# A change to a kernel

A Trainium2 kernel in raw Bass. Each change is traced through the code before it is run; then its result is given, and at the end why.

## The inputs

From the reference program:

~~~python
kernel_name = 'mk_xattn_ffn_d1_seqx_r8_e0f634'
~~~

The reference program's inputs, by name, type and shape:

~~~text
x: float32 [128, 64, 128]
ctx_1024: float32 [128, 64, 128]
mask_BxS2_bf0: bool [128, 64]
L0_xattn_Wq: float32 [128, 1024]
L0_xattn_Wk: float32 [128, 1024]
L0_xattn_Wv: float32 [128, 1024]
L0_xattn_Wo: float32 [1024, 128]
L0_xattn_bo: float32 [128]
L0_ffn_w_gate: float32 [512, 128]
L0_ffn_w_up: float32 [512, 128]
L0_ffn_w_down: float32 [128, 512]
~~~

## The kernel

This version passes the check below. Parts that the changes do not touch are left out, as marked.

~~~python
import math
from contextlib import ExitStack
import numpy as np
import concourse.bass as bass
from concourse import mybir
F32 = mybir.dt.float32
F32R = mybir.dt.float32r
BF16 = mybir.dt.bfloat16
U8 = mybir.dt.uint8
ALU = mybir.AluOpType
ACT = mybir.ActivationFunctionType
AX = mybir.AxisListType.X
P = 128
FLT_MAX = float(np.finfo(np.float32).max)
ROUND = 1.5 * 2.0**23
EPS_LN = 1e-5
EPS_Q = 1e-5
QMAX = 127.0
def build(nc, x, ctx, mask, wq, wk, wv, wo, bo, w_gate, w_up, w_down, ident, causal, chooser, out):
    B, S, D = x.shape
    INNER = wq.shape[1]
    DH = 64
    H = INNER // DH
    HP = H // 2
    F = w_gate.shape[0]
    FB = F // P
    PAIRS = B * S // P
    GP = 4
    GROUPS = PAIRS // GP
    BODY = 2 * GP
    BODIES = PAIRS // BODY
    BANK = 512
    SCALE = DH ** -0.5
    assert D == P and 2 * S == P and H == 16 and PAIRS % BODY == 0 and F == BANK
    tok = lambda a: a.rearrange("b s d -> (b s) d").rearrange("(g q p) d -> g p q d", q=GP, p=P)
    x_g, ctx_g, out_g = tok(x), tok(ctx), tok(out)
    with ExitStack() as es:
        sb = lambda name, shape, dt=F32: es.enter_context(nc.sbuf_tensor(name, shape, dt))
        sem = lambda name: es.enter_context(nc.semaphore(name))
        ps = lambda name, n: es.enter_context(nc.psum_tensor(name, [P, n * BANK], F32))
        ps_s = ps("ps_s", 2)
        ps_kv = ps("ps_kv", 2)
        ps_a = ps("ps_a", 1)
        ps_b = ps("ps_b", 1)
        ps_g = ps("ps_g", 1)
        ps_u = ps("ps_u", 1)
        id_sb = sb("id_sb", [P, P])
        causal_sb = sb("causal_sb", [P, S])
        bo_sb = sb("bo_sb", [P, D])
        m_hi = sb("m_hi", [P, 2, HP, D], F32R)
        m_lo = sb("m_lo", [P, 2, HP, D], F32R)
        n_sb = sb("n_sb", [P, 2, HP, D])
        wg_t = sb("wg_t", [P, F], BF16)
        wu_t = sb("wu_t", [P, F], BF16)
        wd_t = sb("wd_t", [P, FB, D], BF16)
        ws = sb("ws", [P, 3])
        ws_rec = sb("ws_rec", [P, 3])
        ws_half = sb("ws_half", [P, 1])
        neg_half = sb("neg_half", [P, 1])
        neg_round = sb("neg_round", [P, 1])
        bias_sb = sb("bias_sb", [P, PAIRS, S])
        ctx_in = [sb(f"ctx_in{i}", [P, GP, D]) for i in range(2)]
        x_in = [sb(f"x_in{i}", [P, GP, D]) for i in range(2)]
        x_res = [sb(f"x_res{i}", [P, GP, D]) for i in range(2)]
        xn = [sb(f"xn{i}", [P, GP, D]) for i in range(2)]
        ctx_t = [sb(f"ctx_t{i}", [P, GP * P]) for i in range(2)]
        xn_t = [sb(f"xn_t{i}", [P, GP * P]) for i in range(2)]
        ct_hi = sb("ct_hi", [P, GP * P], F32R)
        ct_lo = sb("ct_lo", [P, GP * P], F32R)
        kp = [sb(f"kp{i}", [P, H, GP * P]) for i in range(2)]
        x1 = [sb(f"x1_{i}", [P, GP, D]) for i in range(2)]
        vp = [sb(f"vp{i}", [P, 2, HP, D]) for i in range(2)]
# ... lines 73 to 94 left out
        w_raw = [cut(0), cut(1), cut(2)]
        w_t = [cut(3 + i).rearrange("p (a d) -> p a d", d=D) for i in range(3)]
        wo_sb = cut(6).rearrange("p (a d) -> p a d", d=D)
        f_raw = kp[0][:, :, :].rearrange("p a b -> p (a b)")[:, 0:3 * F].rearrange("p (w f) -> p w f", w=3)
        tern = [hid, hid_q, gated]
        ones_sb = xn2
        f_sum = row_sum
        mask_u8 = sb("mask_u8", [2, PAIRS * S], U8)
        mask_bf = sb("mask_bf", [2, PAIRS * S], BF16)
        choose_f = sb("choose_f", [2, P])
        choose = sb("choose", [2, P], BF16)
        wqkv_in, wo_in, ffn_in, id_in, mask_in, small_in = (sem(n) for n in (
            "wqkv_in", "wo_in", "ffn_in", "id_in", "mask_in", "small_in"))
        ctx_loaded = [sem(f"ctx_loaded{i}") for i in range(2)]
        x_loaded = [sem(f"x_loaded{i}") for i in range(2)]
        xres_loaded = [sem(f"xres_loaded{i}") for i in range(2)]
        stored = [sem(f"stored{i}") for i in range(2)]
        const_set, absum_done, mean_ready, mean_done, tern_step = (sem(n) for n in (
            "const_set", "absum_done", "mean_ready", "mean_done", "tern_step"))
        wt_ready, wt_act, wt_dve, tern_t, tern_evac = (sem(n) for n in (
            "wt_ready", "wt_act", "wt_dve", "tern_t", "tern_evac"))
        m_ready, m_hi_done, m_lo_done, n_ready, n_done = (sem(n) for n in (
            "m_ready", "m_hi_done", "m_lo_done", "n_ready", "n_done"))
        mask_step, maskrow_ready, bias_done = sem("mask_step"), sem("maskrow_ready"), sem("bias_done")
        ctxt_ready, xnt_ready, k_ready, v_ready, scores_ready = (sem(n) for n in (
            "ctxt_ready", "xnt_ready", "k_ready", "v_ready", "scores_ready"))
        pt_ready, attn_ready, xqt_ready, gate_ready, up_ready, ht_ready, down_ready = (sem(n) for n in (
            "pt_ready", "attn_ready", "xqt_ready", "gate_ready", "up_ready", "ht_ready", "down_ready"))
        ctxt_evac, xnt_evac, k_evac, v_evac, pt_evac, xqt_evac, ht_evac, exp_done, tanh_done = (sem(n) for n in (
            "ctxt_evac", "xnt_evac", "k_evac", "v_evac", "pt_evac", "xqt_evac", "ht_evac", "exp_done", "tanh_done"))
        ctlo_ready, biased, max_done, sum_step, ln1_step, xn_ready = (sem(n) for n in (
            "ctlo_ready", "biased", "max_done", "sum_step", "ln1_step", "xn_ready"))
# ... lines 127 to 131 left out
        def live(it, c, back=0):
            return not isinstance(it, int) or 0 <= BODY * it + c - back < PAIRS
        def group_ahead(it, c, n):
            return not isinstance(it, int) or 2 * it + c // GP + n < GROUPS
        def slots(eng, slot, tail):
            for c in range(BODY):
                slot(0, c)
            with eng.Fori(1, BODIES - 1) as it:
                for c in range(BODY):
                    slot(it, c)
            for c in range(BODY + tail):
                slot(BODIES - 1, c)
        block = es.enter_context(nc.Block())
        @block.sync
        def _(sp):
            sp.dma_start(id_sb[:], ident).then_inc(id_in, 16)
            for w, dst in zip((wq, wk, wv), w_raw):
                sp.dma_start(dst, w).then_inc(wqkv_in, 16)
            for w, t in enumerate((w_gate, w_up)):
                sp.dma_start(f_raw[:, w, :].rearrange("p (a d) -> p a d", d=D),
                             t.rearrange("(a p) d -> p a d", p=P)).then_inc(ffn_in, 16)
            sp.dma_start(f_raw[:, 2, :], w_down).then_inc(ffn_in, 16)
            sp.dma_start(wo_sb, wo.rearrange("(a p) e -> p a e", p=P)).then_inc(wo_in, 16)
            for g in range(2):
                sp.dma_start(x_in[g][:], x_g[g]).then_inc(x_loaded[g], 16)
                sp.dma_start(ctx_in[g][:], ctx_g[g]).then_inc(ctx_loaded[g], 16)
            sp.dma_start(mask_u8[:, :].rearrange("b (p j) -> b p j", j=S),
                         mask.rearrange("(p b) j -> b p j", b=2)).then_inc(mask_in, 16)
            sp.dma_start(causal_sb[:], causal).then_inc(small_in, 16)
            sp.dma_start(choose_f[:], chooser).then_inc(small_in, 16)
            sp.dma_start(bo_sb[:], bo.rearrange("(o d) -> o d", o=1).broadcast_to([P, D])).then_inc(small_in, 16)
            sp.dma_start(x_res[0][:], x_g[0]).then_inc(xres_loaded[0], 16)
            def group(it, par):
                g = 2 * it + par
                dyn = lambda v, k: v[g + k] if isinstance(it, int) else v[bass.ds(g + k, 1)].rearrange(
                    "o p q d -> (o p) q d")
                if group_ahead(it, par * GP, 2):
                    sp.wait_ge(xn_ready, GP * g + GP)
                    sp.dma_start(x_in[par][:], dyn(x_g, 2)).then_inc(x_loaded[par], 16)
                    sp.wait_ge(ctxt_ready, g + 1)
                    sp.dma_start(ctx_in[par][:], dyn(ctx_g, 2)).then_inc(ctx_loaded[par], 16)
                if group_ahead(it, par * GP, 1):
                    if not isinstance(it, int) or g:
                        sp.wait_ge(x1_done, GP * g)
                    sp.dma_start(x_res[1 - par][:], dyn(x_g, 1)).then_inc(xres_loaded[1 - par], 16)
                if not isinstance(it, int) or g:
                    sp.wait_ge(x2_done, GP * g)
                    sp.dma_start(dyn(out_g, -1), x1[1 - par][:]).then_inc(stored[1 - par], 16)
            for par in range(2):
                group(0, par)
            with sp.Fori(1, BODIES - 1) as it:
                for par in range(2):
                    group(it, par)
            for par in range(2):
                group(BODIES - 1, par)
            sp.wait_ge(x2_done, PAIRS)
            sp.dma_start(out_g[GROUPS - 1], x1[1][:]).then_inc(stored[1], 16)
            for i in range(2):
                sp.wait_ge(stored[i], 16 * BODIES)
        @block.tensor
        def _(pe):
# ... lines 193 to 195 left out
            pe.wait_ge(id_in, 16)
            pe.wait_ge(wqkv_in, 48)
            for w in range(3):
                for half in range(2):
                    for k in range(4):
                        a = 4 * half + k
                        t = nc.tensor.transpose(banks[2 * w + half][:, k * P:(k + 1) * P],
                                                w_raw[w][:, a * P:(a + 1) * P], id_sb[:])
                    t.then_inc(wt_ready, 1)
            pe.wait_ge(absum_done, 3)
            pe.wait_ge(const_set, 3)
            mm(ps_g[:, 0:3], ones_sb[:], f_sum[:, 0:3], start=True, stop=True).then_inc(mean_ready, 1)
            for w in range(3):
                pe.wait_ge(tern_step, 3 * w + 3)
                if w == 0:
                    pe.wait_ge(mean_done, 1)
                if w == 2:
                    pe.wait_ge(tern_evac, 1)
                dst = (ps_g, ps_u, ps_g)[w]
                for k in range(4):
                    t = nc.tensor.transpose(dst[:, k * P:(k + 1) * P], tern[w][:, k * P:(k + 1) * P], id_sb[:])
                t.then_inc(tern_t, 1)
            pe.wait_ge(wt_act, 3)
            pe.wait_ge(wt_dve, 3)
            for par in range(2):
                r = slice(DH * par, DH * par + DH)
                for half in range(2):
                    for k in range(4):
                        a = 4 * half + k
                        t = mm(banks[2 * par + half][:, k * P:(k + 1) * P], w_t[1][r, a, :], w_t[0][r, a, :],
                               start=True, stop=True)
                    t.then_inc(m_ready, 1)
            pe.wait_ge(wo_in, 16)
            pe.wait_ge(tern_evac, 3)
            for par in range(2):
                r = slice(DH * par, DH * par + DH)
                for half in range(2):
                    for k in range(4):
                        a = 4 * half + k
                        t = mm(banks[4 + 2 * par + half][:, k * P:(k + 1) * P], w_t[2][r, a, :], wo_sb[r, a, :],
                               start=True, stop=True)
                    t.then_inc(n_ready, 1)
            pe.wait_ge(mask_step, 2)
            for k in range(8):
                if k < 4:
                    pe.wait_ge(m_lo_done, k + 1)
                else:
                    pe.wait_ge(n_done, k - 3)
                mm(banks[k], choose[:], mask_bf[:, k * BANK:(k + 1) * BANK],
                   start=True, stop=True).then_inc(maskrow_ready, 1)
            def transpose_group(par):
                for src, dst, done in ((ctx_in, ps_b, ctxt_ready), (xn, ps_a, xnt_ready)):
                    for k in range(GP):
                        t = nc.tensor.transpose(dst[:, k * P:(k + 1) * P], src[par][:, k, :], id_sb[:])
                    t.then_inc(done, 1)
            def k_unit(h, bank):
                dst = ps_kv[:, bank * BANK:(bank + 1) * BANK]
                hi, lo = m_hi[:, h % 2, h // 2, :], m_lo[:, h % 2, h // 2, :]
                mm(dst, hi, ct_hi[:], start=True, stop=False)
                mm(dst, hi, ct_lo[:], start=False, stop=False)
                mm(dst, lo, ct_hi[:], start=False, stop=True).then_inc(k_ready, 1)
            pe.wait_ge(bias_done, 8)
            pe.wait_ge(ctx_loaded[0], 16)
            pe.wait_ge(xn_ready, GP)
            transpose_group(0)
            pe.wait_ge(ctxt_evac, 2)
            pe.wait_ge(ctlo_ready, 1)
            for h in range(H):
                if h >= 2:
                    pe.wait_ge(k_evac, h - 1)
                k_unit(h, h % 2)
            pe.wait_ge(ctx_loaded[1], 16)
            pe.wait_ge(xn_ready, 2 * GP)
            pe.wait_ge(xnt_evac, 1)
            transpose_group(1)
            def slot(it, c):
                s = BODY * it + c
                g, q, par = 2 * it + c // GP, c % GP, c // GP % 2
                def v_unit(u):
                    b, half = u // 2, u % 2
                    if live(it, c, 1) or u:
                        pe.wait_ge(v_evac, 4 * s + u)
                    for h2 in range(2):
                        t = mm(ps_kv[h2 * S:(h2 + 1) * S, 0:BANK],
                               ctx_t[par][:, q * P + b * S:q * P + b * S + S],
                               n_sb[:, h2, 4 * half:4 * half + 4, :].rearrange("p a e -> p (a e)"),
                               start=True, stop=True)
                    t.then_inc(v_ready, 1)
                def v_and_k(units):
                    for u in units:
                        if live(it, c):
                            v_unit(u)
                            if group_ahead(it, c, 1):
                                if q == 0 and u == 0:
                                    pe.wait_ge(ctlo_ready, g + 2)
                                pe.wait_ge(k_evac, 16 + 4 * s + u)
                                k_unit(4 * q + u, 1)
                if live(it, c):
                    if q == 0:
                        pe.wait_ge(k_evac, 16 * g + 16)
                        pe.wait_ge(xnt_evac, g + 1)
                    if live(it, c, 1):
                        pe.wait_ge(biased, s)
# ... lines 299 to 317 left out
                def prob_transposes(half, dst):
                    for k in range(4):
                        a = 4 * half + k
                        t = nc.tensor.transpose(
                            dst[:, k * P:(k + 1) * P],
                            prob[(c - 1) % 2][:, 2 * a:2 * a + 2, :].rearrange("p h j -> p (h j)"), id_sb[:])
                    t.then_inc(pt_ready, 1)
# ... lines 325 to 337 left out
                v_and_k((0,))
# ... lines 339 to 345 left out
                v_and_k((1,))
                if live(it, c, 1):
                    pe.wait_ge(pt_evac, 2 * s)
                    pe.wait_ge(v_evac, 4 * s)
# ... lines 350 to 356 left out
                v_and_k((2, 3))
                if live(it, c) and q == GP - 1 and group_ahead(it, c, 2):
                    pe.wait_ge(ctx_loaded[par], 16 * (it + 2))
                    pe.wait_ge(xn_ready, GP * g + 3 * GP)
                    pe.wait_ge(x1_done, s)
# ... lines 362 to 364 left out
        def _(act):
# ... lines 366 to 369 left out
            for w in range(3):
                act.wait_ge(wt_ready, 2 * w + 1)
                copy(flat(w_t[w][:, 0:4, :]), banks[2 * w]).then_inc(wt_act, 1)
            for w, dst in enumerate((wg_t[:, :], wu_t[:, :], flat(wd_t[:, :, :]))):
                act.wait_ge(tern_t, w + 1)
                copy(dst, (ps_g, ps_u, ps_g)[w][:, :]).then_inc(tern_evac, 1)
            for k in range(4):
                act.wait_ge(m_ready, k + 1)
                copy(flat(m_hi[:, k // 2, 4 * (k % 2):4 * (k % 2) + 4, :]), banks[k], scale=SCALE).then_inc(m_hi_done, 1)
            for k in range(4):
                act.wait_ge(n_ready, k + 1)
                copy(flat(n_sb[:, k // 2, 4 * (k % 2):4 * (k % 2) + 4, :]), banks[4 + k]).then_inc(n_done, 1)
            def take_group(par, g):
                act.wait_ge(ctxt_ready, g + 1)
                copy(ctx_t[par][:], ps_b[:, :]).then_inc(ctxt_evac, 1)
                copy(ct_hi[:], ps_b[:, :]).then_inc(ctxt_evac, 1)
                act.wait_ge(xnt_ready, g + 1)
                copy(xn_t[par][:], ps_a[:, :]).then_inc(xnt_evac, 1)
            def take_k(par, h, n, bank):
                act.wait_ge(k_ready, n)
                copy(kp[par][:, h, :], ps_kv[:, bank * BANK:(bank + 1) * BANK]).then_inc(k_evac, 1)
            take_group(0, 0)
            for h in range(H):
                take_k(0, h, h + 1, h % 2)
            take_group(1, 1)
            def slot(it, c):
                s = BODY * it + c
                g, q, par = 2 * it + c // GP, c % GP, c // GP % 2
                def take_v(u):
                    if live(it, c):
                        b, half = u // 2, u % 2
                        act.wait_ge(v_ready, 4 * s + u + 1)
                        copy(flat(vp[c % 2][:, b, 4 * half:4 * half + 4, :]), ps_kv[:, 0:BANK]).then_inc(v_evac, 1)
                def take_k_quarter(u):
                    if live(it, c) and group_ahead(it, c, 1):
                        take_k(1 - par, 4 * q + u, 16 + 4 * s + u + 1, 1)
                if live(it, c, 2):
                    act.wait_ge(xqt_ready, s - 1)
                    nc.scalar.activation(xq_t[:], ps_u[:, 0:P], ACT.Identity, bias=neg_round[:]).then_inc(xqt_evac, 1)
                if live(it, c, 3):
                    act.wait_ge(ht_ready, s - 2)
                    nc.scalar.activation(flat(hid_t[:, :, :]), ps_b[:, :], ACT.Identity,
                                         bias=neg_round[:]).then_inc(ht_evac, 1)
                if live(it, c, 1):
                    for half, src in enumerate((ps_a, ps_b)):
                        act.wait_ge(pt_ready, 2 * s - 1 + half)
                        copy(flat(prob_t[:, 4 * half:4 * half + 4, :]), src[:, :]).then_inc(pt_evac, 1)
                if live(it, c, 2):
                    act.wait_ge(gate_ready, s - 1)
                    act.wait_ge(ln2_step, LN2_STEPS * (s - 1))
                    nc.scalar.activation(tanh_sb[:], ps_g[:, :], ACT.Tanh,
                                         scale=g_half[:, (c - 2) % 4:(c - 2) % 4 + 1]).then_inc(tanh_done, 1)
                take_v(0)
                take_k_quarter(0)
                take_v(1)
                if live(it, c):
                    act.wait_ge(shifted, s + 1)
                    nc.scalar.activation(prob[c % 2][:], prob[c % 2][:], ACT.Exp).then_inc(exp_done, 1)
                take_k_quarter(1)
                for u in (2, 3):
                    take_v(u)
                    take_k_quarter(u)
                if live(it, c) and q == GP - 1 and group_ahead(it, c, 2):
                    take_group(par, g + 2)
            slots(act, slot, 3)
        @block.vector
        def _(dve):
            v = nc.vector
            v.memset(ones_sb[:], 1.0).then_inc(const_set, 1)
            v.memset(neg_half[:], -0.5).then_inc(const_set, 1)
            v.memset(neg_round[:], -ROUND).then_inc(const_set, 1)
            dve.wait_ge(ffn_in, 48)
            for w in range(3):
                v.tensor_reduce(f_sum[:, w:w + 1], f_raw[:, w, :], AX, ALU.add,
                                apply_absolute_value=True).then_inc(absum_done, 1)
            banks = [ps_s[:, 0:BANK], ps_s[:, BANK:], ps_kv[:, 0:BANK], ps_kv[:, BANK:],
                     ps_a[:, :], ps_b[:, :], ps_g[:, :], ps_u[:, :]]
            flat = lambda t: t.rearrange("p a d -> p (a d)")
            for w in range(3):
                dve.wait_ge(wt_ready, 2 * w + 2)
                v.tensor_copy(flat(w_t[w][:, 4:8, :]), banks[2 * w + 1]).then_inc(wt_dve, 1)
            dve.wait_ge(mean_ready, 1)
            v.tensor_scalar(ws[:], ps_g[:, 0:3], 1.0 / (F * D), EPS_Q, ALU.mult, ALU.max).then_inc(mean_done, 1)
            dve.wait_ge(mean_done, 1)
            v.reciprocal(ws_rec[:], ws[:]).then_inc(mean_done, 1)
            v.tensor_scalar(ws_half[:], ws[:, 0:1], 0.5, None, ALU.mult).then_inc(mean_done, 1)
            dve.wait_ge(mean_done, 3)
            for w in range(3):
                v.tensor_scalar(tern[w][:], f_raw[:, w, :], ws_rec[:, w:w + 1], ROUND,
                                ALU.mult, ALU.add).then_inc(tern_step, 1)
                dve.wait_ge(tern_step, 3 * w + 1)
                v.tensor_scalar(tern[w][:], tern[w][:], ROUND, 1.0, ALU.subtract, ALU.min).then_inc(tern_step, 1)
                dve.wait_ge(tern_step, 3 * w + 2)
                v.tensor_scalar(tern[w][:], tern[w][:], -1.0, None, ALU.max).then_inc(tern_step, 1)
            dve.wait_ge(mask_in, 16)
            dve.wait_ge(small_in, 48)
            v.tensor_copy(mask_bf[:], mask_u8[:]).then_inc(mask_step, 1)
            v.tensor_copy(choose[:], choose_f[:]).then_inc(mask_step, 1)
            for k in range(4):
                dve.wait_ge(m_hi_done, k + 1)
                v.scalar_tensor_tensor(flat(m_lo[:, k // 2, 4 * (k % 2):4 * (k % 2) + 4, :]), banks[k], SCALE,
                                       flat(m_hi[:, k // 2, 4 * (k % 2):4 * (k % 2) + 4, :]).bitcast(F32),
                                       ALU.mult, ALU.subtract).then_inc(m_lo_done, 1)
            def ln1_stats(par, q, t, first):
                if first is not None:
                    dve.wait_ge(x_loaded[par], first)
                v.bn_stats(st1[:], x_in[par][:, q, :]).then_inc(ln1_step, 1)
            def ln1_aggregate(t):
                v.bn_aggr(mv1[:], st1[:]).then_inc(ln1_step, 1)
                dve.wait_ge(ln1_step, LN1_STEPS * t + 2)
                v.tensor_scalar(ve1[:], mv1[:, 1:2], EPS_LN, None, ALU.add).then_inc(ln1_step, 1)
            def ln1_apply(par, q, t):
                dve.wait_ge(rstd1_done, t + 1)
                v.tensor_scalar(xn[par][:, q, :], x_in[par][:, q, :], mv1[:, 0:1], rs1[:],
                                ALU.subtract, ALU.mult).then_inc(xn_ready, 1)
            def split_ctx(par, g):
                dve.wait_ge(ctxt_evac, 2 * g + 2)
                v.tensor_tensor(ct_lo[:], ctx_t[par][:], ct_hi[:].bitcast(F32), ALU.subtract).then_inc(ctlo_ready, 1)
            for t in range(GP):
# ... lines 489 to 492 left out
            for k in range(8):
                dve.wait_ge(maskrow_ready, k + 1)
                n = BANK // S
                v.scalar_tensor_tensor(bias_sb[:, k * n:(k + 1) * n, :],
                                       banks[k].rearrange("p (n j) -> p n j", j=S), -FLT_MAX,
                                       causal_sb[:].rearrange("p (o j) -> p o j", o=1).broadcast_to([P, n, S]),
                                       ALU.mult, ALU.min).then_inc(bias_done, 1)
            split_ctx(0, 0)
            for t in range(GP, 2 * GP):
# ... lines 502 to 602 left out
        def _(pool):
            p = nc.gpsimd
            def rstd(dst, src, done):
                p.tensor_tensor(dst[:], src[:], neg_half[:], ALU.pow).then_inc(done, 1)
            def residual(par, g, loaded):
                pool.wait_ge(xres_loaded[par], loaded)
                p.tensor_tensor(x_res[par][:], x_res[par][:],
                                bo_sb[:].rearrange("p (o d) -> p o d", o=1).broadcast_to([P, GP, D]),
                                ALU.add).then_inc(xres_ready, 1)
            pool.wait_ge(const_set, 3)
            for t in range(2 * GP):
                pool.wait_ge(ln1_step, LN1_STEPS * (t + 1))
                rstd(rs1, ve1, rstd1_done)
            pool.wait_ge(small_in, 48)
            def slot(it, c):
                s = BODY * it + c
                q, par = c % GP, c // GP % 2
                rows = lambda t: t[:].rearrange("p (h o) -> p h o", o=1).broadcast_to([P, H, S])
                if live(it, c) and q == 0:
                    residual(par, 2 * it + par, 16 * (it + 1))
                if live(it, c):
                    pool.wait_ge(max_done, s + 1)
                    p.tensor_tensor(prob[c % 2][:], prob[c % 2][:], rows(row_max[c % 2]),
                                    ALU.subtract).then_inc(shifted, 1)
                if live(it, c) and group_ahead(it, c, 2):
                    pool.wait_ge(ln1_step, LN1_STEPS * (s + BODY + 1))
                    rstd(rs1, ve1, rstd1_done)
                if live(it, c):
                    pool.wait_ge(sum_step, 2 * s + 2)
                    p.tensor_tensor(prob[c % 2][:], prob[c % 2][:], rows(row_rec[c % 2]),
                                    ALU.mult).then_inc(normed, 1)
                if live(it, c, 1):
                    pool.wait_ge(ln2_step, LN2_STEPS * (s - 1) + 3)
                    rstd(rs2, ve2, rstd2_done)
            slots(pool, slot, 3)
_INS = ["x", "ctx_1024", "mask_BxS2_bf0", "L0_xattn_Wq", "L0_xattn_Wk", "L0_xattn_Wv", "L0_xattn_Wo",
        "L0_xattn_bo", "L0_ffn_w_gate", "L0_ffn_w_up", "L0_ffn_w_down"]
def kernel(**inputs):
# ... lines 641 to 647 left out
    S = inputs["x"].shape[1]
# ... lines 649 to 652 left out
    for name, a in arrays.items():
        args.append(nc.dram_tensor(name, a.shape, mybir.dt.from_np(a.dtype), kind="ExternalInput").ap())
    out = nc.dram_tensor("out", inputs["x"].shape, F32, kind="ExternalOutput").ap()
# ... lines 656 to 659 left out
~~~

## The check

Each version is built for the chip and then run in the instruction-level simulator with its race detector on. The run must end, and the outputs must be finite and agree with the reference within bounds. A version can fail by a data race, a semaphore race, a deadlock, NaN or inf, wrong values, a read of memory that it has not written, or a refusal by the build. The simulator fills memory that was never written with NaN and refuses most reads of bytes that still belong to an earlier tile.

## Change 1, to the kernel above

~~~diff
--- before.py
+++ after.py
@@ -49,7 +49,8 @@
         bo_sb = sb("bo_sb", [P, D])
         m_hi = sb("m_hi", [P, 2, HP, D], F32R)
         m_lo = sb("m_lo", [P, 2, HP, D], F32R)
-        n_sb = sb("n_sb", [P, 2, HP, D])
+        n_hi = sb("n_hi", [P, 2, HP, D], F32R)
+        n_lo = sb("n_lo", [P, 2, HP, D], F32R)
         wg_t = sb("wg_t", [P, F], BF16)
         wu_t = sb("wu_t", [P, F], BF16)
         wd_t = sb("wd_t", [P, FB, D], BF16)
@@ -63,10 +64,10 @@
         x_in = [sb(f"x_in{i}", [P, GP, D]) for i in range(2)]
         x_res = [sb(f"x_res{i}", [P, GP, D]) for i in range(2)]
         xn = [sb(f"xn{i}", [P, GP, D]) for i in range(2)]
-        ctx_t = [sb(f"ctx_t{i}", [P, GP * P]) for i in range(2)]
+        ctx_t = sb("ctx_t", [P, GP * P])
         xn_t = [sb(f"xn_t{i}", [P, GP * P]) for i in range(2)]
-        ct_hi = sb("ct_hi", [P, GP * P], F32R)
-        ct_lo = sb("ct_lo", [P, GP * P], F32R)
+        ct_hi = [sb(f"ct_hi{i}", [P, GP * P], F32R) for i in range(2)]
+        ct_lo = [sb(f"ct_lo{i}", [P, GP * P], F32R) for i in range(2)]
         kp = [sb(f"kp{i}", [P, H, GP * P]) for i in range(2)]
         x1 = [sb(f"x1_{i}", [P, GP, D]) for i in range(2)]
         vp = [sb(f"vp{i}", [P, 2, HP, D]) for i in range(2)]
@@ -99,12 +100,13 @@
         tern = [hid, hid_q, gated]
         ones_sb = xn2
         f_sum = row_sum
-        mask_u8 = sb("mask_u8", [2, PAIRS * S], U8)
-        mask_bf = sb("mask_bf", [2, PAIRS * S], BF16)
+        spare = kp[0][0:2, :, :].rearrange("p a b -> p (a b)")
+        mask_bf = spare[:, 2048:4096].bitcast(BF16)
+        mask_u8 = spare[:, 4096:5120].bitcast(U8)
         choose_f = sb("choose_f", [2, P])
         choose = sb("choose", [2, P], BF16)
-        wqkv_in, wo_in, ffn_in, id_in, mask_in, small_in = (sem(n) for n in (
-            "wqkv_in", "wo_in", "ffn_in", "id_in", "mask_in", "small_in"))
+        wqkv_in, wo_in, ffn_in, id_in, mask_in, small_in, bo_in = (sem(n) for n in (
+            "wqkv_in", "wo_in", "ffn_in", "id_in", "mask_in", "small_in", "bo_in"))
         ctx_loaded = [sem(f"ctx_loaded{i}") for i in range(2)]
         x_loaded = [sem(f"x_loaded{i}") for i in range(2)]
         xres_loaded = [sem(f"xres_loaded{i}") for i in range(2)]
@@ -113,8 +115,8 @@
             "const_set", "absum_done", "mean_ready", "mean_done", "tern_step"))
         wt_ready, wt_act, wt_dve, tern_t, tern_evac = (sem(n) for n in (
             "wt_ready", "wt_act", "wt_dve", "tern_t", "tern_evac"))
-        m_ready, m_hi_done, m_lo_done, n_ready, n_done = (sem(n) for n in (
-            "m_ready", "m_hi_done", "m_lo_done", "n_ready", "n_done"))
+        m_ready, m_hi_done, m_lo_done, n_ready, n_hi_done, n_lo_done = (sem(n) for n in (
+            "m_ready", "m_hi_done", "m_lo_done", "n_ready", "n_hi_done", "n_lo_done"))
         mask_step, maskrow_ready, bias_done = sem("mask_step"), sem("maskrow_ready"), sem("bias_done")
         ctxt_ready, xnt_ready, k_ready, v_ready, scores_ready = (sem(n) for n in (
             "ctxt_ready", "xnt_ready", "k_ready", "v_ready", "scores_ready"))
@@ -144,22 +146,23 @@
         block = es.enter_context(nc.Block())
         @block.sync
         def _(sp):
+            sp.dma_start(mask_u8.rearrange("b (p j) -> b p j", j=S),
+                         mask.rearrange("(p b) j -> b p j", b=2)).then_inc(mask_in, 16)
+            sp.dma_start(causal_sb[:], causal).then_inc(small_in, 16)
+            sp.dma_start(choose_f[:], chooser).then_inc(small_in, 16)
             sp.dma_start(id_sb[:], ident).then_inc(id_in, 16)
-            for w, dst in zip((wq, wk, wv), w_raw):
+            for w, dst in zip((wk, wq, wv), (w_raw[1], w_raw[0], w_raw[2])):
                 sp.dma_start(dst, w).then_inc(wqkv_in, 16)
             for w, t in enumerate((w_gate, w_up)):
                 sp.dma_start(f_raw[:, w, :].rearrange("p (a d) -> p a d", d=D),
                              t.rearrange("(a p) d -> p a d", p=P)).then_inc(ffn_in, 16)
             sp.dma_start(f_raw[:, 2, :], w_down).then_inc(ffn_in, 16)
+            sp.dma_start(x_in[0][:], x_g[0]).then_inc(x_loaded[0], 16)
+            sp.dma_start(ctx_in[0][:], ctx_g[0]).then_inc(ctx_loaded[0], 16)
             sp.dma_start(wo_sb, wo.rearrange("(a p) e -> p a e", p=P)).then_inc(wo_in, 16)
-            for g in range(2):
-                sp.dma_start(x_in[g][:], x_g[g]).then_inc(x_loaded[g], 16)
-                sp.dma_start(ctx_in[g][:], ctx_g[g]).then_inc(ctx_loaded[g], 16)
-            sp.dma_start(mask_u8[:, :].rearrange("b (p j) -> b p j", j=S),
-                         mask.rearrange("(p b) j -> b p j", b=2)).then_inc(mask_in, 16)
-            sp.dma_start(causal_sb[:], causal).then_inc(small_in, 16)
-            sp.dma_start(choose_f[:], chooser).then_inc(small_in, 16)
-            sp.dma_start(bo_sb[:], bo.rearrange("(o d) -> o d", o=1).broadcast_to([P, D])).then_inc(small_in, 16)
+            sp.dma_start(bo_sb[:], bo.rearrange("(o d) -> o d", o=1).broadcast_to([P, D])).then_inc(bo_in, 16)
+            sp.dma_start(x_in[1][:], x_g[1]).then_inc(x_loaded[1], 16)
+            sp.dma_start(ctx_in[1][:], ctx_g[1]).then_inc(ctx_loaded[1], 16)
             sp.dma_start(x_res[0][:], x_g[0]).then_inc(xres_loaded[0], 16)
             def group(it, par):
                 g = 2 * it + par
@@ -193,10 +196,15 @@
             mm = nc.tensor.matmul
             banks = [ps_s[:, 0:BANK], ps_s[:, BANK:], ps_kv[:, 0:BANK], ps_kv[:, BANK:],
                      ps_a[:, :], ps_b[:, :], ps_g[:, :], ps_u[:, :]]
+            pe.wait_ge(mask_step, 2)
+            for k in range(8):
+                mm(banks[k], choose[:], mask_bf[:, k * BANK:(k + 1) * BANK],
+                   start=True, stop=True).then_inc(maskrow_ready, 1)
             pe.wait_ge(id_in, 16)
             pe.wait_ge(wqkv_in, 48)
             for w in range(3):
                 for half in range(2):
+                    pe.wait_ge(bias_done, 2 * w + half + 1)
                     for k in range(4):
                         a = 4 * half + k
                         t = nc.tensor.transpose(banks[2 * w + half][:, k * P:(k + 1) * P],
@@ -204,17 +212,8 @@
                     t.then_inc(wt_ready, 1)
             pe.wait_ge(absum_done, 3)
             pe.wait_ge(const_set, 3)
+            pe.wait_ge(bias_done, 8)
             mm(ps_g[:, 0:3], ones_sb[:], f_sum[:, 0:3], start=True, stop=True).then_inc(mean_ready, 1)
-            for w in range(3):
-                pe.wait_ge(tern_step, 3 * w + 3)
-                if w == 0:
-                    pe.wait_ge(mean_done, 1)
-                if w == 2:
-                    pe.wait_ge(tern_evac, 1)
-                dst = (ps_g, ps_u, ps_g)[w]
-                for k in range(4):
-                    t = nc.tensor.transpose(dst[:, k * P:(k + 1) * P], tern[w][:, k * P:(k + 1) * P], id_sb[:])
-                t.then_inc(tern_t, 1)
             pe.wait_ge(wt_act, 3)
             pe.wait_ge(wt_dve, 3)
             for par in range(2):
@@ -225,77 +224,83 @@
                         t = mm(banks[2 * par + half][:, k * P:(k + 1) * P], w_t[1][r, a, :], w_t[0][r, a, :],
                                start=True, stop=True)
                     t.then_inc(m_ready, 1)
-            pe.wait_ge(wo_in, 16)
-            pe.wait_ge(tern_evac, 3)
-            for par in range(2):
-                r = slice(DH * par, DH * par + DH)
-                for half in range(2):
-                    for k in range(4):
-                        a = 4 * half + k
-                        t = mm(banks[4 + 2 * par + half][:, k * P:(k + 1) * P], w_t[2][r, a, :], wo_sb[r, a, :],
-                               start=True, stop=True)
-                    t.then_inc(n_ready, 1)
-            pe.wait_ge(mask_step, 2)
-            for k in range(8):
-                if k < 4:
-                    pe.wait_ge(m_lo_done, k + 1)
-                else:
-                    pe.wait_ge(n_done, k - 3)
-                mm(banks[k], choose[:], mask_bf[:, k * BANK:(k + 1) * BANK],
-                   start=True, stop=True).then_inc(maskrow_ready, 1)
             def transpose_group(par):
                 for src, dst, done in ((ctx_in, ps_b, ctxt_ready), (xn, ps_a, xnt_ready)):
                     for k in range(GP):
                         t = nc.tensor.transpose(dst[:, k * P:(k + 1) * P], src[par][:, k, :], id_sb[:])
                     t.then_inc(done, 1)
-            def k_unit(h, bank):
-                dst = ps_kv[:, bank * BANK:(bank + 1) * BANK]
+            def k_unit(h, par, dst):
                 hi, lo = m_hi[:, h % 2, h // 2, :], m_lo[:, h % 2, h // 2, :]
-                mm(dst, hi, ct_hi[:], start=True, stop=False)
-                mm(dst, hi, ct_lo[:], start=False, stop=False)
-                mm(dst, lo, ct_hi[:], start=False, stop=True).then_inc(k_ready, 1)
-            pe.wait_ge(bias_done, 8)
+                mm(dst, hi, ct_hi[par][:], start=True, stop=False)
+                mm(dst, hi, ct_lo[par][:], start=False, stop=False)
+                mm(dst, lo, ct_hi[par][:], start=False, stop=True).then_inc(k_ready, 1)
             pe.wait_ge(ctx_loaded[0], 16)
             pe.wait_ge(xn_ready, GP)
             transpose_group(0)
-            pe.wait_ge(ctxt_evac, 2)
+            pe.wait_ge(wo_in, 16)
+            pe.wait_ge(mean_done, 1)
+            for par in range(2):
+                r = slice(DH * par, DH * par + DH)
+                for half in range(2):
+                    if par == 1:
+                        pe.wait_ge(ctxt_evac, 2)
+                        pe.wait_ge(xnt_evac, 1)
+                    for k in range(4):
+                        a = 4 * half + k
+                        t = mm(banks[(6, 4)[par] + half][:, k * P:(k + 1) * P], w_t[2][r, a, :], wo_sb[r, a, :],
+                               start=True, stop=True)
+                    t.then_inc(n_ready, 1)
+            for w, dst in enumerate((ps_g, ps_u, ps_g)):
+                pe.wait_ge(tern_step, 3 * w + 3)
+                if w < 2:
+                    pe.wait_ge(n_lo_done, w + 1)
+                else:
+                    pe.wait_ge(tern_evac, 1)
+                for k in range(4):
+                    t = nc.tensor.transpose(dst[:, k * P:(k + 1) * P], tern[w][:, k * P:(k + 1) * P], id_sb[:])
+                t.then_inc(tern_t, 1)
             pe.wait_ge(ctlo_ready, 1)
+            pe.wait_ge(m_lo_done, 4)
             for h in range(H):
                 if h >= 2:
                     pe.wait_ge(k_evac, h - 1)
-                k_unit(h, h % 2)
+                k_unit(h, 0, banks[2 + h % 2])
             pe.wait_ge(ctx_loaded[1], 16)
             pe.wait_ge(xn_ready, 2 * GP)
-            pe.wait_ge(xnt_evac, 1)
+            pe.wait_ge(n_lo_done, 4)
             transpose_group(1)
             def slot(it, c):
                 s = BODY * it + c
                 g, q, par = 2 * it + c // GP, c % GP, c // GP % 2
-                def v_unit(u):
-                    b, half = u // 2, u % 2
-                    if live(it, c, 1) or u:
-                        pe.wait_ge(v_evac, 4 * s + u)
-                    for h2 in range(2):
-                        t = mm(ps_kv[h2 * S:(h2 + 1) * S, 0:BANK],
-                               ctx_t[par][:, q * P + b * S:q * P + b * S + S],
-                               n_sb[:, h2, 4 * half:4 * half + 4, :].rearrange("p a e -> p (a e)"),
-                               start=True, stop=True)
-                    t.then_inc(v_ready, 1)
-                def v_and_k(units):
-                    for u in units:
-                        if live(it, c):
-                            v_unit(u)
-                            if group_ahead(it, c, 1):
-                                if q == 0 and u == 0:
-                                    pe.wait_ge(ctlo_ready, g + 2)
-                                pe.wait_ge(k_evac, 16 + 4 * s + u)
-                                k_unit(4 * q + u, 1)
+                def v_and_k(u):
+                    v_dst, k_dst = (banks[2], banks[3]) if u in (0, 3) else (banks[0], banks[1])
+                    if live(it, c):
+                        if u == 0 and live(it, c, 1):
+                            pe.wait_ge(v_evac, 8 * s)
+                        elif u == 1:
+                            pe.wait_ge(biased, s + 1)
+                        elif u:
+                            pe.wait_ge(v_evac, 8 * s + (4, 2)[u == 3])
+                        h2, half = u // 2, u % 2
+                        hi, lo = (w[:, h2, 4 * half:4 * half + 4, :].rearrange("p a e -> p (a e)") for w in (n_hi, n_lo))
+                        cols = slice(q * P, q * P + P)
+                        mm(v_dst, ct_hi[par][:, cols], hi, start=True, stop=False)
+                        mm(v_dst, ct_hi[par][:, cols], lo, start=False, stop=False)
+                        mm(v_dst, ct_lo[par][:, cols], hi, start=False, stop=True).then_inc(v_ready, 1)
+                    if live(it, c) and group_ahead(it, c, 1):
+                        if q == 0 and u == 0:
+                            pe.wait_ge(ctlo_ready, g + 2)
+                        if u != 1:
+                            pe.wait_ge(k_evac, 16 + 4 * s + (0, None, 2, 1)[u])
+                        k_unit(4 * q + u, 1 - par, k_dst)
                 if live(it, c):
                     if q == 0:
                         pe.wait_ge(k_evac, 16 * g + 16)
                         pe.wait_ge(xnt_evac, g + 1)
                     if live(it, c, 1):
-                        pe.wait_ge(biased, s)
+                        pe.wait_ge(v_evac, 8 * s - 2)
+                        if not isinstance(it, int) or group_ahead(it, c - 1, 1):
+                            pe.wait_ge(k_evac, 16 + 4 * s - 1)
                     for half in range(2):
                         for b in range(2):
                             cols = slice(q * P + b * S, q * P + b * S + S)
@@ -335,7 +340,7 @@
                     if live(it, c, 3):
                         pe.wait_ge(ht_evac, s - 2)
                     prob_transposes(1, ps_b)
-                v_and_k((0,))
+                v_and_k(0)
                 if live(it, c, 3):
                     pe.wait_ge(ht_evac, s - 2)
                     if live(it, c, 1):
@@ -343,10 +348,10 @@
                     for k in range(FB):
                         t = mm(ps_a[:, D:2 * D], hid_t[:, k, :], wd_t[:, k, :], start=(k == 0), stop=(k == FB - 1))
                     t.then_inc(down_ready, 1)
-                v_and_k((1,))
+                v_and_k(1)
                 if live(it, c, 1):
                     pe.wait_ge(pt_evac, 2 * s)
-                    pe.wait_ge(v_evac, 4 * s)
+                    pe.wait_ge(v_evac, 8 * s)
                     if live(it, c, 3):
                         pe.wait_ge(x2_done, s - 2)
                     for a in range(HP):
@@ -354,7 +359,8 @@
                             t = mm(ps_a[b * S:(b + 1) * S, 0:D], prob_t[:, a, b * S:(b + 1) * S],
                                    vp[(c - 1) % 2][:, b, a, :], start=(a == 0), stop=(a == HP - 1))
                     t.then_inc(attn_ready, 1)
-                v_and_k((2, 3))
+                v_and_k(2)
+                v_and_k(3)
                 if live(it, c) and q == GP - 1 and group_ahead(it, c, 2):
                     pe.wait_ge(ctx_loaded[par], 16 * (it + 2))
                     pe.wait_ge(xn_ready, GP * g + 3 * GP)
@@ -370,39 +376,44 @@
             for w in range(3):
                 act.wait_ge(wt_ready, 2 * w + 1)
                 copy(flat(w_t[w][:, 0:4, :]), banks[2 * w]).then_inc(wt_act, 1)
-            for w, dst in enumerate((wg_t[:, :], wu_t[:, :], flat(wd_t[:, :, :]))):
-                act.wait_ge(tern_t, w + 1)
-                copy(dst, (ps_g, ps_u, ps_g)[w][:, :]).then_inc(tern_evac, 1)
             for k in range(4):
                 act.wait_ge(m_ready, k + 1)
                 copy(flat(m_hi[:, k // 2, 4 * (k % 2):4 * (k % 2) + 4, :]), banks[k], scale=SCALE).then_inc(m_hi_done, 1)
-            for k in range(4):
-                act.wait_ge(n_ready, k + 1)
-                copy(flat(n_sb[:, k // 2, 4 * (k % 2):4 * (k % 2) + 4, :]), banks[4 + k]).then_inc(n_done, 1)
             def take_group(par, g):
                 act.wait_ge(ctxt_ready, g + 1)
-                copy(ctx_t[par][:], ps_b[:, :]).then_inc(ctxt_evac, 1)
-                copy(ct_hi[:], ps_b[:, :]).then_inc(ctxt_evac, 1)
+                if not isinstance(g, int) or g:
+                    act.wait_ge(ctlo_ready, g)
+                copy(ctx_t[:], ps_b[:, :]).then_inc(ctxt_evac, 1)
+                copy(ct_hi[par][:], ps_b[:, :]).then_inc(ctxt_evac, 1)
                 act.wait_ge(xnt_ready, g + 1)
                 copy(xn_t[par][:], ps_a[:, :]).then_inc(xnt_evac, 1)
             def take_k(par, h, n, bank):
                 act.wait_ge(k_ready, n)
-                copy(kp[par][:, h, :], ps_kv[:, bank * BANK:(bank + 1) * BANK]).then_inc(k_evac, 1)
+                copy(kp[par][:, h, :], banks[bank]).then_inc(k_evac, 1)
             take_group(0, 0)
+            for k in range(4):
+                act.wait_ge(n_ready, k + 1)
+                copy(flat(n_hi[:, k // 2, 4 * (k % 2):4 * (k % 2) + 4, :]),
+                     banks[(6, 7, 4, 5)[k]]).then_inc(n_hi_done, 1)
+            for w, dst in enumerate((wg_t[:, :], wu_t[:, :], flat(wd_t[:, :, :]))):
+                act.wait_ge(tern_t, w + 1)
+                copy(dst, (ps_g, ps_u, ps_g)[w][:, :]).then_inc(tern_evac, 1)
             for h in range(H):
-                take_k(0, h, h + 1, h % 2)
+                take_k(0, h, h + 1, 2 + h % 2)
             take_group(1, 1)
             def slot(it, c):
                 s = BODY * it + c
                 g, q, par = 2 * it + c // GP, c % GP, c // GP % 2
                 def take_v(u):
                     if live(it, c):
-                        b, half = u // 2, u % 2
+                        h2, half = u // 2, u % 2
                         act.wait_ge(v_ready, 4 * s + u + 1)
-                        copy(flat(vp[c % 2][:, b, 4 * half:4 * half + 4, :]), ps_kv[:, 0:BANK]).then_inc(v_evac, 1)
+                        for b in range(2):
+                            copy(flat(vp[c % 2][h2 * S:(h2 + 1) * S, b, 4 * half:4 * half + 4, :]),
+                                 banks[(2, 0, 0, 2)[u]][b * S:(b + 1) * S, :]).then_inc(v_evac, 1)
                 def take_k_quarter(u):
                     if live(it, c) and group_ahead(it, c, 1):
-                        take_k(1 - par, 4 * q + u, 16 + 4 * s + u + 1, 1)
+                        take_k(1 - par, 4 * q + u, 16 + 4 * s + u + 1, (3, 1, 1, 3)[u])
                 if live(it, c, 2):
                     act.wait_ge(xqt_ready, s - 1)
                     nc.scalar.activation(xq_t[:], ps_u[:, 0:P], ACT.Identity, bias=neg_round[:]).then_inc(xqt_evac, 1)
@@ -438,38 +449,27 @@
             v.memset(ones_sb[:], 1.0).then_inc(const_set, 1)
             v.memset(neg_half[:], -0.5).then_inc(const_set, 1)
             v.memset(neg_round[:], -ROUND).then_inc(const_set, 1)
+            banks = [ps_s[:, 0:BANK], ps_s[:, BANK:], ps_kv[:, 0:BANK], ps_kv[:, BANK:],
+                     ps_a[:, :], ps_b[:, :], ps_g[:, :], ps_u[:, :]]
+            flat = lambda t: t.rearrange("p a d -> p (a d)")
+            dve.wait_ge(mask_in, 16)
+            v.tensor_copy(mask_bf, mask_u8).then_inc(mask_step, 1)
+            dve.wait_ge(small_in, 32)
+            v.tensor_copy(choose[:], choose_f[:]).then_inc(mask_step, 1)
+            for k in range(8):
+                dve.wait_ge(maskrow_ready, k + 1)
+                n = BANK // S
+                v.scalar_tensor_tensor(bias_sb[:, k * n:(k + 1) * n, :],
+                                       banks[k].rearrange("p (n j) -> p n j", j=S), -FLT_MAX,
+                                       causal_sb[:].rearrange("p (o j) -> p o j", o=1).broadcast_to([P, n, S]),
+                                       ALU.mult, ALU.min).then_inc(bias_done, 1)
+            for w in range(3):
+                dve.wait_ge(wt_ready, 2 * w + 2)
+                v.tensor_copy(flat(w_t[w][:, 4:8, :]), banks[2 * w + 1]).then_inc(wt_dve, 1)
             dve.wait_ge(ffn_in, 48)
             for w in range(3):
                 v.tensor_reduce(f_sum[:, w:w + 1], f_raw[:, w, :], AX, ALU.add,
                                 apply_absolute_value=True).then_inc(absum_done, 1)
-            banks = [ps_s[:, 0:BANK], ps_s[:, BANK:], ps_kv[:, 0:BANK], ps_kv[:, BANK:],
-                     ps_a[:, :], ps_b[:, :], ps_g[:, :], ps_u[:, :]]
-            flat = lambda t: t.rearrange("p a d -> p (a d)")
-            for w in range(3):
-                dve.wait_ge(wt_ready, 2 * w + 2)
-                v.tensor_copy(flat(w_t[w][:, 4:8, :]), banks[2 * w + 1]).then_inc(wt_dve, 1)
-            dve.wait_ge(mean_ready, 1)
-            v.tensor_scalar(ws[:], ps_g[:, 0:3], 1.0 / (F * D), EPS_Q, ALU.mult, ALU.max).then_inc(mean_done, 1)
-            dve.wait_ge(mean_done, 1)
-            v.reciprocal(ws_rec[:], ws[:]).then_inc(mean_done, 1)
-            v.tensor_scalar(ws_half[:], ws[:, 0:1], 0.5, None, ALU.mult).then_inc(mean_done, 1)
-            dve.wait_ge(mean_done, 3)
-            for w in range(3):
-                v.tensor_scalar(tern[w][:], f_raw[:, w, :], ws_rec[:, w:w + 1], ROUND,
-                                ALU.mult, ALU.add).then_inc(tern_step, 1)
-                dve.wait_ge(tern_step, 3 * w + 1)
-                v.tensor_scalar(tern[w][:], tern[w][:], ROUND, 1.0, ALU.subtract, ALU.min).then_inc(tern_step, 1)
-                dve.wait_ge(tern_step, 3 * w + 2)
-                v.tensor_scalar(tern[w][:], tern[w][:], -1.0, None, ALU.max).then_inc(tern_step, 1)
-            dve.wait_ge(mask_in, 16)
-            dve.wait_ge(small_in, 48)
-            v.tensor_copy(mask_bf[:], mask_u8[:]).then_inc(mask_step, 1)
-            v.tensor_copy(choose[:], choose_f[:]).then_inc(mask_step, 1)
-            for k in range(4):
-                dve.wait_ge(m_hi_done, k + 1)
-                v.scalar_tensor_tensor(flat(m_lo[:, k // 2, 4 * (k % 2):4 * (k % 2) + 4, :]), banks[k], SCALE,
-                                       flat(m_hi[:, k // 2, 4 * (k % 2):4 * (k % 2) + 4, :]).bitcast(F32),
-                                       ALU.mult, ALU.subtract).then_inc(m_lo_done, 1)
             def ln1_stats(par, q, t, first):
                 if first is not None:
                     dve.wait_ge(x_loaded[par], first)
@@ -484,20 +484,37 @@
                                 ALU.subtract, ALU.mult).then_inc(xn_ready, 1)
             def split_ctx(par, g):
                 dve.wait_ge(ctxt_evac, 2 * g + 2)
-                v.tensor_tensor(ct_lo[:], ctx_t[par][:], ct_hi[:].bitcast(F32), ALU.subtract).then_inc(ctlo_ready, 1)
+                v.tensor_tensor(ct_lo[par][:], ctx_t[:], ct_hi[par][:].bitcast(F32), ALU.subtract).then_inc(ctlo_ready, 1)
+            def low_part(dst, src, hi, factor, done):
+                v.scalar_tensor_tensor(flat(dst), src, factor, flat(hi).bitcast(F32),
+                                       ALU.mult, ALU.subtract).then_inc(done, 1)
             for t in range(GP):
                 ln1_stats(0, t, t, 16 if t == 0 else None)
                 dve.wait_ge(ln1_step, LN1_STEPS * t + 1)
                 ln1_aggregate(t)
                 ln1_apply(0, t, t)
-            for k in range(8):
-                dve.wait_ge(maskrow_ready, k + 1)
-                n = BANK // S
-                v.scalar_tensor_tensor(bias_sb[:, k * n:(k + 1) * n, :],
-                                       banks[k].rearrange("p (n j) -> p n j", j=S), -FLT_MAX,
-                                       causal_sb[:].rearrange("p (o j) -> p o j", o=1).broadcast_to([P, n, S]),
-                                       ALU.mult, ALU.min).then_inc(bias_done, 1)
+                dve.wait_ge(m_hi_done, t + 1)
+                half = slice(4 * (t % 2), 4 * (t % 2) + 4)
+                low_part(m_lo[:, t // 2, half, :], banks[t], m_hi[:, t // 2, half, :], SCALE, m_lo_done)
+                if t == 0:
+                    dve.wait_ge(mean_ready, 1)
+                    v.tensor_scalar(ws[:], ps_g[:, 0:3], 1.0 / (F * D), EPS_Q, ALU.mult, ALU.max).then_inc(mean_done, 1)
+                    dve.wait_ge(mean_done, 1)
+                    v.reciprocal(ws_rec[:], ws[:]).then_inc(mean_done, 1)
+                    v.tensor_scalar(ws_half[:], ws[:, 0:1], 0.5, None, ALU.mult).then_inc(mean_done, 1)
             split_ctx(0, 0)
+            dve.wait_ge(mean_done, 3)
+            for w in range(3):
+                v.tensor_scalar(tern[w][:], f_raw[:, w, :], ws_rec[:, w:w + 1], ROUND,
+                                ALU.mult, ALU.add).then_inc(tern_step, 1)
+                dve.wait_ge(tern_step, 3 * w + 1)
+                v.tensor_scalar(tern[w][:], tern[w][:], ROUND, 1.0, ALU.subtract, ALU.min).then_inc(tern_step, 1)
+                dve.wait_ge(tern_step, 3 * w + 2)
+                v.tensor_scalar(tern[w][:], tern[w][:], -1.0, None, ALU.max).then_inc(tern_step, 1)
+            for k in range(4):
+                dve.wait_ge(n_hi_done, k + 1)
+                half = slice(4 * (k % 2), 4 * (k % 2) + 4)
+                low_part(n_lo[:, k // 2, half, :], banks[(6, 7, 4, 5)[k]], n_hi[:, k // 2, half, :], 1.0, n_lo_done)
             for t in range(GP, 2 * GP):
                 ln1_stats(1, t - GP, t, 16 if t == GP else None)
                 dve.wait_ge(ln1_step, LN1_STEPS * t + 1)
@@ -613,7 +630,7 @@
             for t in range(2 * GP):
                 pool.wait_ge(ln1_step, LN1_STEPS * (t + 1))
                 rstd(rs1, ve1, rstd1_done)
-            pool.wait_ge(small_in, 48)
+            pool.wait_ge(bo_in, 16)
             def slot(it, c):
                 s = BODY * it + c
                 q, par = c % GP, c // GP % 2
~~~

### Trace

1. Hunks in order.
- Buffers: `n_sb` becomes `n_hi`, `n_lo` (F32R). `ctx_t` becomes single; `ct_hi`, `ct_lo` become pairs. The mask tiles become views of `kp[0]`.
- Semaphores: `bo_in`, `n_hi_done`, `n_lo_done` are new; `n_done` goes.
- SP: mask, causal and chooser load first; bo counts on `bo_in`.
- PE preamble: mask rows, weight transposes, mean, M, group 0 transposes, N, ternary transposes, K.
- PE slot: V is three 128-row F32R matmuls per unit; V/K units use banks 2/3 (u=0,3) or 0/1 (u=1,2).
- ACT: two copies per V unit, so `v_evac` gains 8 per slot; the N and ternary copies move.
- DVE: the preamble is reordered. Pool waits on `bo_in`.

2. Space per partition. `n_lo` adds 8192 bytes, the `ct_*` pairs add 4096, one `ctx_t` returns 2048, and the mask tiles return 4096+8192. The net is -2048 bytes.

3. Views in `kp[0]`. It has 16*512 = 8192 fp32 columns. `f_raw` holds 0..1535, `mask_bf` 2048..4095 (4096 bf16) and `mask_u8` 4096..5119 (4096 bytes). Eight banks of 512 give PAIRS*S = 4096, so the views fit and are disjoint. Does the first `take_k(0,...)` overwrite a live view? It follows `k_ready`, after PE's own mask matmuls and after PE waited `tern_step` 9, the last DVE read of `f_raw`; `mask_u8` was consumed before `mask_step`. The body of `cut` is left out; `w_raw` is already live beside `f_raw` in the first version, so those two are separate.

4. Mask phase. DVE waits `mask_in` 16 and `small_in` 32; exactly two DMAs now count there, so 32 means both landed. The eight matmuls start on untouched banks. Weight transposes into bank 2w+half wait `bias_done, 2*w + half + 1`, the read of that very bank. Mean into ps_g waits `bias_done, 8`.

5. M and group 0. M writes banks 0..3 after `wt_act` 3 and `wt_dve` 3, which also free banks 4 and 5 (Wv) for `transpose_group(0)`. DVE's t loop waits `m_hi_done` 1..4, while ACT reaches these copies before `take_group`. At t=0 `mean_ready` comes from a matmul ahead of M on PE. `xn_ready` 4 therefore arrives, with Pool needing only `const_set` and `ln1_step`. No cycle.

6. N. Banks 6 and 7 are written after `mean_done, 1`, which is the read of ps_g. Banks 4 and 5 wait `ctxt_evac` 2 and `xnt_evac` 1. ACT and DVE both map k to (6,7,4,5), matching PE's `(6, 4)[par] + half`. DVE finishes `tern_step` 9 before `n_lo`; PE issues all N before waiting `tern_step`. Ternary transpose 0 into ps_g needs `n_lo_done` 1 (bank 6), transpose 1 into ps_u needs 2 (bank 7), and transpose 2 needs `tern_evac` 1. The removed `tern_evac` 3 wait: ACT's `k_evac` copies come after the ternary copies, and PE waits for `k_evac` before slots; ACT is a strict FIFO in the Trainium skill's TensorE page, so gate use of wg_t is behind them.

7. First K. Banks 2 and 3 held M k=2,3; `m_lo_done, 4` and `ctlo_ready, 1` close that. `transpose_group(1)` into ps_a and ps_b waits `n_lo_done, 4`, whose reads are behind `n_hi_done`. `take_group(1,1)` waits `ctlo_ready` 1 before replacing the single `ctx_t`.

8. Slot 0. q=0 waits `k_evac` 16, freeing banks 2 and 3. Scores fill banks 0 and 1. u=0 uses 2 and 3. u=1 waits `biased, 1` before writing banks 0 and 1. u=2 waits `v_evac` 4 (units 0 and 1, two copies each) and `k_evac` 18, freeing 0 and 1. u=3 waits `v_evac` 2 and `k_evac` 17, freeing 2 and 3. ACT reads `(2,0,0,2)[u]` and `(3,1,1,3)[u]`, agreeing with PE.

9. A middle slot, s=10. Scores wait `v_evac` 78 = 8*9+6, unit 2 of slot 9, and `k_evac` 55 = 16+36+3, K unit 2. The dropped `biased, s` is covered by slot 9's u=1 wait on `biased` 10. u=0 waits `v_evac` 80 and `k_evac` 56, everything earlier.

10. Last slots. At s=60 the previous slot still made K units, so `group_ahead(it, c - 1, 1)` is true and the wait 255 is reachable. From s=61 none are made and the wait is skipped. At tail s=64 attention waits `v_evac` 512 = 64*8.

11. Does the earlier `biased, s + 1` wait deadlock? Scores for slot s are already issued on PE. PE holds back attention for slot s-1, placed after `v_and_k(1)`. A cycle needs DVE to demand `attn_ready` before its bias add for s. The DVE slot body is left out, so its order cannot be read; the printed exp chain on ACT needs the bias add early. On ACT, `take_v(1)` precedes exp, and bias does not depend on exp. This stays a residual risk.

12. V values. Stationary `ct_hi[par][:, cols]` is [128,128], moving is [128,512], output a full bank of 128 tokens with b*64+j as rows. ACT copies rows b*64.. into `vp` partitions h2*64.., column b, reproducing the old layout from `ps_kv[h2*S...]` with batch b. The first matmul has start=True, the others add; hi*hi+hi*lo+lo*hi is the scheme already used for K. F32R operands are written as F32R by ACT and DVE. Starts at 0 and 64 suit the quadrants.

13. Reuse of `ct_hi[par]`/`ct_lo[par]`. Group g+2 refills them after PE's transposes, which follow `v_and_k(3)` of group g's last slot. `ctx_t` waits `ctlo_ready, g` with the argument g+2, meaning group g+1's split, which PE waited for at q=0 of group g. `vp[c%2]` is refilled behind `v_ready` of slot s+1, after attention of slot s-1 in slot s.

14. Weighing. Every printed bank reuse has a wait with a matching count, and space shrinks. The riskiest new access is V/K unit 1 writing the score banks; `pe.wait_ge(biased, s + 1)` closes it, with the left-out DVE order as the remaining doubt. The forecast is a pass.

Verdict before the run: it passes the check (chance of passing: 83 in 100).

### Result

The version passed the check.

## Why change 1 passed

A near version failed with a semaphore race:

~~~text
SemaphoreRace: SP (I-65) increments semaphore 105:small_in from 32 to 48 and is not ordered after DVE (I-3725)'s wait for it >= 32, which can be met by SP (I-53) (incremented it to 16), SP (I-54) (incremented it to 32) and also by SP (I-54) (incremented it to 32) and this update: on hardware the wait may pass after either.
~~~

From that version to this one:

~~~diff
--- before.py
+++ after.py
@@ -106,6 +106,6 @@
         choose_f = sb("choose_f", [2, P])
         choose = sb("choose", [2, P], BF16)
-        wqkv_in, wo_in, ffn_in, id_in, mask_in, small_in = (sem(n) for n in (
-            "wqkv_in", "wo_in", "ffn_in", "id_in", "mask_in", "small_in"))
+        wqkv_in, wo_in, ffn_in, id_in, mask_in, small_in, bo_in = (sem(n) for n in (
+            "wqkv_in", "wo_in", "ffn_in", "id_in", "mask_in", "small_in", "bo_in"))
         ctx_loaded = [sem(f"ctx_loaded{i}") for i in range(2)]
         x_loaded = [sem(f"x_loaded{i}") for i in range(2)]
@@ -161,5 +161,5 @@
             sp.dma_start(ctx_in[0][:], ctx_g[0]).then_inc(ctx_loaded[0], 16)
             sp.dma_start(wo_sb, wo.rearrange("(a p) e -> p a e", p=P)).then_inc(wo_in, 16)
-            sp.dma_start(bo_sb[:], bo.rearrange("(o d) -> o d", o=1).broadcast_to([P, D])).then_inc(small_in, 16)
+            sp.dma_start(bo_sb[:], bo.rearrange("(o d) -> o d", o=1).broadcast_to([P, D])).then_inc(bo_in, 16)
             sp.dma_start(x_in[1][:], x_g[1]).then_inc(x_loaded[1], 16)
             sp.dma_start(ctx_in[1][:], ctx_g[1]).then_inc(ctx_loaded[1], 16)
@@ -631,5 +631,5 @@
                 pool.wait_ge(ln1_step, LN1_STEPS * (t + 1))
                 rstd(rs1, ve1, rstd1_done)
-            pool.wait_ge(small_in, 48)
+            pool.wait_ge(bo_in, 16)
             def slot(it, c):
                 s = BODY * it + c
~~~

The easiest place to break was the constants' semaphore. DVE now waits `dve.wait_ge(small_in, 32)` before copying `choose`, ahead of everything else it does with the weights, while the `bo` load is issued later on SP. The version that passes sends that load to its own semaphore, `.then_inc(bo_in, 16)`, and Pool waits `pool.wait_ge(bo_in, 16)`. Only the causal and chooser loads then count on `small_in`, so 32 can be reached in one way: both have landed in full.

The near version left `bo` on `small_in`. Its message names SP (I-65), the increment from 32 to 48, as not ordered after DVE's wait for 32, which SP (I-53) and (I-54) were meant to meet. The rule is in the DMA skill page: each engine a DMA uses posts its own +1, and two DMAs in flight on one semaphore can together fill a count before the earlier one has landed. Parts of `bo` could therefore stand in for missing parts of causal or chooser.

In the kernel before the change all three loads counted on `small_in`, but DVE and Pool both waited for 48, the total, which only full completion of all three reaches.

On a chip. No chip run of this version is shown, and a pass in the simulator leaves that open.

The trace in hindsight. The forecast was right. Step 4 decided it: "exactly two DMAs now count there, so 32 means both landed" is the exact property whose absence failed the near version. One detail of step 3 is loose: the last DVE read of `f_raw` brings `tern_step` to 7, not 9, and PE's wait for 9 covers it. Step 11 left the DVE slot order open because its body is not printed; the pass settles, for the simulator only, that the `biased, s + 1` wait does not deadlock. Step 3's view of `cut` and `w_raw` rested on left-out lines.

To carry over. When a wait on a semaphore shared by several DMAs is lowered to less than their total, check that every other DMA that counts on that semaphore is ordered after the wait or after the DMAs that the wait counts; here the later load was ordered after neither, and a semaphore of its own cured it.
